# A change to a kernel

A Trainium2 kernel in Tile. Each change is traced through the code before it is run; then its result is given, and at the end why.

## The inputs

From the reference program:

~~~python
kernel_name = 'mk_cond_seq_d4_seqx_r4_36b2bd'
~~~

The reference program's inputs, by name, type and shape:

~~~text
x: float32 [64, 64, 256]
cond_256: float32 [64, 64]
L0_cond_norm_w: float32 [256, 64]
L0_cond_up_w: float32 [2048, 256]
L0_cond_down_w: float32 [256, 1024]
L1_cond_attn_gamma_w: float32 [256, 64]
L1_cond_attn_beta_w: float32 [256, 64]
L1_cond_W_q: float32 [256, 256]
L1_cond_W_k: float32 [256, 256]
L1_cond_W_v: float32 [256, 256]
L1_cond_W_o: float32 [256, 256]
L1_cond_attn_alpha_w: float32 [256, 64]
L1_cond_ffn_gamma_w: float32 [256, 64]
L1_cond_ffn_beta_w: float32 [256, 64]
L1_cond_gate_w: float32 [1024, 256]
L1_cond_hidden_w: float32 [1024, 256]
L1_cond_out_w: float32 [256, 1024]
L1_cond_out_b: float32 [256]
L1_cond_ffn_alpha_w: float32 [256, 64]
L2_cond_weight: float32 [256]
L2_cond_bias: float32 [256]
L2_cond_lin_w: float32 [256, 64]
L2_cond_lin_b: float32 [256]
L3_cond_Wd: float32 [128, 256]
L3_cond_bd: float32 [128]
L3_cond_Wu: float32 [256, 128]
L3_cond_bu: float32 [256]
L3_cond_Wdd: float32 [32768, 64]
L3_cond_bdd: float32 [32768]
L3_cond_Wdu: float32 [32768, 64]
L3_cond_bdu: float32 [32768]
~~~

## The kernel

This version passes the check below.

~~~python
from contextlib import ExitStack
import concourse.bass as bass
import concourse.tile as tile
from concourse import mybir
from concourse.masks import make_identity
from concourse._compat import with_exitstack
F32 = mybir.dt.float32
F32R = mybir.dt.float32r
BF16 = mybir.dt.bfloat16
AF = mybir.ActivationFunctionType
ALU = mybir.AluOpType
AX = mybir.AxisListType
PSUM = bass.MemoryType.PSUM
DRAM = bass.MemoryType.DRAM
P = 128
NB = 64
L = 64
D = 256
NTOK = NB * L
T = 512
NBLK = NTOK // T
BB = T // L
TT = T // P
FF = 1024
BN = 128
SEQ = ("clsxol", "2lms0", "31")
LAG = {0: [], 1: [], 2: [], 3: [0, 1]}
BW = {k: 1 for k in range(-8, 0)}
G, PTS, WL, PL = 2, 3, 3, 6
X1 = 5
MAGIC = 12582912.0
V_NORM, V_AG, V_AB, V_AA, V_FG, V_FB, V_FA, V_LIN = range(8)
@with_exitstack
def tile_kernel(ctx: ExitStack, tc, xT, x, condT, cw, upT, downT, qkvT, woT, ghT, outT_w,
                vecs, rows, g1, g2, gb, out):
    nc = tc.nc
    const = ctx.enter_context(tc.tile_pool(name="const", bufs=1))
    wts = ctx.enter_context(tc.tile_pool(name="wts", bufs=1))
    main = ctx.enter_context(tc.tile_pool(name="main", bufs=1))
    dram = ctx.enter_context(tc.tile_pool(name="dram", bufs=1, space=DRAM))
    x1d = dram.tile([NTOK, D], F32, name="x1d")
    x2d = dram.tile([NTOK, D], F32, name="x2d")
    alphad = dram.tile([3, NB, D], F32, name="alphad")
    s1d = dram.tile([2, NB, 128, BN], F32, name="s1d")
    s2d = dram.tile([2, NB, 64, D], F32, name="s2d")
    pools = {}
    side = ExitStack()
    pools["kv"] = side.enter_context(tc.tile_pool(name="kv", bufs=1, side="right"))
    phase = ExitStack()
    pools["a"] = phase.enter_context(tc.tile_pool(name="a", bufs=1))
    pools["ps"] = phase.enter_context(tc.tile_pool(name="psa", bufs=1, space=PSUM))
    pools["tags"] = dict(mm=8)
    uid = [0]
    def bank(tag):
        uid[0] += 1
        tags = pools["tags"]
        if tag not in tags:
            tag = "mm"
        return pools["ps"].tile([P, 512], F32, tag=tag, bufs=tags[tag], name=f"{tag}_{uid[0]}")
    def block(name):
        return main.tile([P, TT, D], F32, tag="x1", bufs=X1, name=name)
    def tok(ap, i):
        return ap[i * T:(i + 1) * T, :].rearrange("(t p) d -> p t d", p=P)
    def mm3(out, l, r, first, last):
        nc.tensor.matmul(out, lhsT=l[0], rhs=r[0], start=first, stop=False)
        nc.tensor.matmul(out, lhsT=l[0], rhs=r[1], start=False, stop=False)
        nc.tensor.matmul(out, lhsT=l[1], rhs=r[0], start=False, stop=last)
    def b3(ap):
        return ap.rearrange("p (b l) -> p b l", l=L)
    zero = const.tile([P, P], BF16, name="zero")
    nc.vector.memset(zero, 0.0)
    def warm(n):
        if n:
            wb = bank("mm")
            for _ in range(n):
                nc.tensor.matmul(wb, lhsT=zero, rhs=zero.unsqueeze(1).broadcast_to([P, 4, P]), start=True, stop=True)
    ident = const.tile([P, P], F32, name="ident")
    make_identity(nc, ident)
    nhalf = const.tile([P, TT], F32, name="nhalf")
    nc.gpsimd.memset(nhalf, -0.5)
    ct = const.tile([P, NB], F32, name="ct")
    for s in range(2):
        nc.sync.dma_start(out=ct[s * 64:(s + 1) * 64], in_=condT)
    gl = [pools["a"].tile([P, P], F32R, name=f"gl{k}") for k in range(2)]
    gf = main.tile([P, P], F32, tag="xg", bufs=2, name="gf")
    nc.vector.memset(gf, 0.0)
    for s in range(2):
        h = slice(s * 64, (s + 1) * 64)
        nc.vector.tensor_scalar(gf[h, h], ct[h], 0.1, None, ALU.mult)
    nc.scalar.copy(gl[0], gf)
    nc.vector.tensor_tensor(gl[1], gf, gl[0].bitcast(F32), ALU.subtract)
    cv = const.tile([P, 8, 2, NB], F32, name="cv")
    vc = const.tile([P, 7, 2], F32, name="vc")
    w2 = const.tile([P, 2], F32, name="w2")
    par = const.tile([P, 2], F32, name="par")
    def bc(v, c, i):
        return cv[:, v, c, i * BB:(i + 1) * BB].unsqueeze(2).broadcast_to([P, BB, L])
    def cond_vector(cwv):
        pb = bank("mm")
        for c in range(2):
            nc.tensor.matmul(pb[:, c * NB:(c + 1) * NB], lhsT=cwv[:, c * P:(c + 1) * P], rhs=ct[0:64],
                             start=True, stop=True)
        return pb[:, 0:2 * NB].rearrange("p (c b) -> p c b", c=2)
    def cond_norm():
        cwn = main.tile([64, D], F32, tag="st", bufs=2, name="cwn")
        nc.sync.dma_start(out=cwn, in_=cw[:, V_NORM, :])
        nc.vector.tensor_scalar(cv[:, V_NORM], cond_vector(cwn), 1.0, None, ALU.add)
    def cond_rest():
        part = const.tile([P, 1], mybir.dt.int32, name="part")
        nc.gpsimd.iota(part, pattern=[[0, 1]], base=0, channel_multiplier=1)
        pbit = const.tile([P, 1], mybir.dt.int32, name="pbit")
        nc.vector.tensor_scalar(pbit, part, 16, None, ALU.bitwise_and)
        pf = const.tile([P, 1], F32, name="pf")
        nc.vector.tensor_copy(pf, pbit)
        nc.vector.tensor_scalar(par[:, 1:2], pf, 1.0 / 16.0, None, ALU.mult)
        nc.vector.tensor_scalar(par[:, 0:1], pf, -1.0 / 16.0, 1.0, ALU.mult, ALU.add)
        nc.sync.dma_start(out=vc, in_=vecs)
        nc.vector.tensor_tensor(w2, vc[:, 1, :], vc[:, 1, :], ALU.mult)
        bo = main.tile([NB, D], F32, tag="junk", bufs=1, name="bo")
        nc.sync.dma_start(out=bo, in_=rows[0:1, :].broadcast_to([NB, D]))
        al = main.tile([NB, 3, D], F32, tag="xn", bufs=1, name="al")
        for v0 in (1, 5):
            n = min(4, 8 - v0)
            cwt = main.tile([64, 4, D], F32, tag="x1", bufs=X1, name=f"cwt{v0}")
            nc.sync.dma_start(out=cwt[:, :n], in_=cw[:, v0:v0 + n, :])
            for v in range(v0, v0 + n):
                src = cond_vector(cwt[:, v - v0])
                if v != V_LIN:
                    nc.vector.tensor_copy(cv[:, v], src)
                    continue
                th = main.tile([P, 2, NB], F32, tag="st", bufs=2, name="th")
                for c in range(2):
                    nc.scalar.activation(th[:, c], src[:, c], AF.Tanh, bias=vc[:, 3, c:c + 1])
                    nc.vector.tensor_scalar(th[:, c], th[:, c], vc[:, 2, c:c + 1], vc[:, 1, c:c + 1],
                                            ALU.add, ALU.mult)
                    nc.vector.tensor_scalar(cv[:, v, c], th[:, c], vc[:, 2, c:c + 1], None, ALU.add)
            for i, v in enumerate((V_AA, V_FA)):
                if v0 <= v < v0 + n:
                    pb = bank("mm")
                    nc.tensor.matmul(pb[:NB, :D], lhsT=ct[0:64], rhs=cwt[:, v - v0], start=True, stop=True)
                    nc.vector.tensor_copy(al[:, i], pb[:NB, :D])
        nc.vector.tensor_tensor(al[:, 2], al[:, 1], bo, ALU.mult)
        nc.gpsimd.dma_start(out=alphad.rearrange("v b d -> b v d"), in_=al)
    def split_steps(hi, lo, src, kc, n, step, eng=nc.vector):
        v = src.rearrange("(c p) n -> p c n", p=P)
        for c in range(kc):
            for j in range(0, n, step):
                uid[0] += 1
                st = main.tile([P, 512], F32, tag="st", bufs=2, name=f"st{uid[0]}")
                nc.sync.dma_start(out=st[:, :step], in_=v[:, c, j:j + step])
                nc.scalar.copy(hi[:, c, j:j + step], st[:, :step])
                eng.tensor_tensor(lo[:, c, j:j + step], st[:, :step],
                                        hi[:, c, j:j + step].bitcast(F32), ALU.subtract)
                yield True
    def two(pool, name, kc, n):
        return [pool.tile([P, kc, n], F32R, name=f"{name}{k}") for k in range(2)]
    qkv = two(wts, "qkv", 2, 3 * D)
    wo = two(wts, "wo", 2, D)
    ENG = (nc.vector, nc.vector)
    def rsqrt(ss, scale, eps, name, n=TT):
        ms = main.tile([P, TT], F32, tag="ms", bufs=2, name=f"ms_{name}")
        nc.gpsimd.tensor_scalar(ms[:, :n], ss, scale, eps, ALU.mult, ALU.add)
        rs = main.tile([P, TT], F32, tag="rs", bufs=2, name=f"rs_{name}")
        nc.gpsimd.tensor_tensor(rs[:, :n], ms[:, :n], nhalf[:, :n], ALU.pow)
        return rs
    def rms(xb, name):
        ss = main.tile([P, TT], F32, tag="ss", bufs=2, name=f"ss{name}")
        for t in range(TT):
            junk = main.tile([P, D], F32, tag="junk", bufs=1, name=f"junk{name}_{t}")
            nc.scalar.activation(junk, xb[:, t], AF.Square, accum_out=ss[:, t:t + 1])
        return rsqrt(ss, 1.0 / D, 1e-6, name)
    def parts(name):
        return [main.tile([P, 2, T], F32R, tag=k, bufs=2, name=f"{k}{name}") for k in ("xh", "xl")]
    def split(hl, c, xs, eng=nc.vector):
        nc.scalar.copy(hl[0][:, c], xs)
        eng.tensor_tensor(hl[1][:, c], xs, hl[0][:, c].bitcast(F32), ALU.subtract)
    def norm_tm(xb, name):
        rs = rms(xb, name)
        xn = main.tile([P, TT, D], F32, tag="xn", bufs=1, name=f"xn{name}")
        for t in range(TT):
            nc.vector.tensor_scalar(xn[:, t], xb[:, t], rs[:, t:t + 1], None, ALU.mult)
        return xn, parts(name)
    def norm_fm(xn, hl, i, c, vg, vb, e1=nc.vector, e2=nc.vector):
        pt = bank("mm")
        for t in range(TT):
            nc.tensor.transpose(pt[:, t * P:(t + 1) * P], xn[:, t, c * P:(c + 1) * P], ident)
        uid[0] += 1
        xg = main.tile([P, T], F32, tag="xg", bufs=2, name=f"xg{uid[0]}")
        nc.vector.tensor_tensor(b3(xg), b3(pt), bc(vg, c, i), ALU.mult)
        e1.tensor_tensor(b3(xg), b3(xg), bc(vb, c, i), ALU.add)
        split(hl, c, xg, e2)
    def load_rows(which, tag, i):
        at = pools["bc"].tile([P, TT, D], F32, tag=tag, bufs=1, name=f"rows{which}_{i}")
        for h in range(2):
            src = alphad[which, i * BB:(i + 1) * BB, :].rearrange("(t h) d -> h t d", h=2)[h:h + 1]
            nc.sync.dma_start(out=at[h * 64:(h + 1) * 64], in_=src.broadcast_to([64, TT, D]))
        return at
    gen_left = [(g, sd, k) for g, sd in ((g1, s1d), (g2, s2d)) for k in range(32)]
    gen_made = []
    gen_loaded, gen_split_ = [], []
    def gen_load():
        if gen_left:
            g, sd, k = gen_left.pop(0)
            ks = slice(k * 512, (k + 1) * 512)
            uid[0] += 1
            gt = pools["a"].tile([P, 512], F32, tag="gt", bufs=3, name=f"gt{uid[0]}")
            nc.sync.dma_start(out=gt, in_=g[:, ks])
            gen_loaded.append((gt, sd.rearrange("s b x y -> (s b) (x y)")[:, ks]))
    def gen_split():
        if gen_loaded:
            gt, dst = gen_loaded.pop(0)
            uid[0] += 1
            hl = [pools["a"].tile([P, 512], F32R, tag=f"gs{k}", bufs=2, name=f"gs{k}_{uid[0]}") for k in range(2)]
            nc.scalar.copy(hl[0], gt)
            nc.gpsimd.tensor_tensor(hl[1], gt, hl[0].bitcast(F32), ALU.subtract)
            gen_split_.append((hl, dst))
    def gen_make():
        if gen_split_:
            hl, dst = gen_split_.pop(0)
            pb = bank("gen")
            mm3(pb, gl, hl, True, True)
            gen_made.append((pb, dst))
    def gen_store():
        if gen_made:
            pb, dst = gen_made.pop(0)
            uid[0] += 1
            stg = pools["a"].tile([P, 512], F32, tag="stg", bufs=2, name=f"stg{uid[0]}")
            nc.scalar.copy(stg, pb)
            nc.gpsimd.dma_start(out=dst, in_=stg)
    def gen():
        gen_split()
        gen_make()
        gen_store()
        gen_load()
    def l0(hooks):
        pool = pools["a"]
        up = two(pool, "up", 2, 2 * FF)
        wq = pool.tile([P, 8, D], BF16, name="wq")
        sa = const.tile([P, 2], F32, name="sa")
        sb = const.tile([P, 4], F32, name="sb")
        wm = sb[:, 1:2]
        blk, til = {}, {}
        def load_up(j):
            js = slice(j * 512, (j + 1) * 512)
            st = main.tile([P, 2, 512], F32, tag="x1", bufs=X1, name=f"upst{j}")
            nc.sync.dma_start(out=st, in_=upT.rearrange("(c p) n -> p c n", p=P)[:, :, js])
            for c in range(2):
                nc.scalar.copy(up[0][:, c, js], st[:, c])
                nc.vector.tensor_tensor(up[1][:, c, js], st[:, c], up[0][:, c, js].bitcast(F32), ALU.subtract)
        def ternary():
            dv = downT.rearrange("(f p) d -> p f d", p=P)
            ones = main.tile([P, P], F32, tag="junk", bufs=1, name="ones")
            nc.gpsimd.memset(ones, 1.0)
            wd = [block(f"wd{j}") for j in range(2)]
            for j in range(2):
                nc.sync.dma_start(out=wd[j], in_=dv[:, 4 * j:4 * j + 4, :])
                wj = main.tile([P, 4, D], F32, tag="xn", bufs=1, name=f"wj{j}")
                nc.scalar.activation(wj, wd[j], AF.Abs, accum_out=sa[:, j:j + 1])
            til["wd"] = wd
            til["ones"] = ones
        def ternary_rest():
            wd, ones = til.pop("wd"), til.pop("ones")
            nc.vector.tensor_tensor(sb[:, 0:1], sa[:, 0:1], sa[:, 1:2], ALU.add)
            pb = bank("mm")
            nc.tensor.matmul(pb[:, 0:1], lhsT=ones, rhs=sb[:, 0:1], start=True, stop=True)
            nc.vector.tensor_scalar(sb[:, 1:2], pb[:, 0:1], 1.0 / (FF * D), 1e-5, ALU.mult, ALU.max)
            nc.vector.reciprocal(sb[:, 2:3], sb[:, 1:2])
            for j in range(2):
                wj = main.tile([P, 4, D], F32, tag="xn", bufs=1, name=f"wk{j}")
                nc.vector.tensor_scalar(wj, wd[j], sb[:, 2:3], MAGIC, ALU.mult, ALU.add)
                nc.vector.tensor_scalar(wj, wj, -MAGIC, 1.0, ALU.add, ALU.min)
                nc.vector.tensor_scalar(wq[:, 4 * j:4 * j + 4, :], wj, -1.0, None, ALU.max)
        def prep(i, between=None):
            xf = pool.tile([P, 2, T], F32, tag="xf", bufs=1, name=f"xf{i}")
            nc.sync.dma_start(out=xf, in_=xT.rearrange("(c p) t -> p c t", p=P)[:, :, i * T:(i + 1) * T])
            hl = parts(f"l0_{i}")
            for c in range(2):
                xs = main.tile([P, T], F32, tag="xg", bufs=2, name=f"xs{i}_{c}")
                nc.vector.tensor_tensor(b3(xs), b3(xf[:, c]), bc(V_NORM, c, i), ALU.mult)
                split(hl, c, xs)
            if between:
                between()
            xt = block(f"xt{i}")
            nc.sync.dma_start(out=xt, in_=tok(x, i))
            blk[i] = [xt, rms(xt, f"l0_{i}"), hl, None]
        def upper(n, ch):
            i, t = divmod(n, TT)
            xt, rs, (xh, xl), _ = blk[i]
            ts = slice(t * P, (t + 1) * P)
            if ch == 0:
                til[n] = pool.tile([P, FF], F32, tag="h", bufs=2, name=f"h{n}")
            h = til[n]
            pg, pv = bank("up"), bank("up")
            for dst, off in ((pg, FF), (pv, 0)):
                o = slice(off + ch * 512, off + (ch + 1) * 512)
                for c in range(2):
                    mm3(dst, (xh[:, c, ts], xl[:, c, ts]), (up[0][:, c, o], up[1][:, c, o]), c == 0, c == 1)
            g = pool.tile([P, 512], F32, tag="g", bufs=2, name=f"g{n}_{ch}")
            nc.scalar.activation(g, pg, AF.Gelu, scale=rs[:, t:t + 1])
            nc.vector.scalar_tensor_tensor(h[:, ch * 512:(ch + 1) * 512], pv, rs[:, t:t + 1], g,
                                           ALU.mult, ALU.mult)
        def quant(n):
            h = til[n]
            am = pool.tile([P, 4], F32, tag="am", bufs=4, name=f"am{n}")
            nc.vector.tensor_reduce(am[:, 0:1], h, AX.X, ALU.max, apply_absolute_value=True)
            nc.vector.tensor_scalar(am[:, 1:2], am[:, 0:1], 1e-5, 1.0 / 127.0, ALU.max, ALU.mult)
            nc.vector.reciprocal(am[:, 2:3], am[:, 1:2])
            hm = pool.tile([P, FF], F32, tag="hm", bufs=1, name=f"hm{n}")
            nc.vector.tensor_scalar(hm, h, am[:, 2:3], MAGIC, ALU.mult, ALU.add)
            q = pool.tile([P, FF], BF16, tag="q", bufs=2, name=f"q{n}")
            nc.vector.tensor_scalar(q, hm, -MAGIC, 127.0, ALU.add, ALU.min)
            qt = pool.tile([P, 8, P], BF16, tag="qt", bufs=3, name=f"qt{n}")
            nc.sync.dma_start_transpose(out=qt, in_=q)
            til[n] = (am, qt)
        def lower(n):
            i, t = divmod(n, TT)
            am, qt = til.pop(n)
            if t == 0:
                blk[i][3] = block(f"x1_{i}")
            xt, x1 = blk[i][0], blk[i][3]
            nc.vector.tensor_scalar(am[:, 3:4], am[:, 1:2], wm, None, ALU.mult)
            py = bank("mm")
            for f in range(8):
                nc.tensor.matmul(py[:, :D], lhsT=qt[:, f, :], rhs=wq[:, f, :], start=f == 0, stop=f == 7)
            nc.vector.scalar_tensor_tensor(x1[:, t], py[:, :D], am[:, 3:4], xt[:, t], ALU.mult, ALU.add)
            if t == TT - 1:
                nc.gpsimd.dma_start(out=tok(x1d, i), in_=x1)
                del blk[i]
        acts = dict(w=lambda: warm(1), W=lambda: warm(5), l=gen_load, s=gen_split, m=gen_make, o=gen_store, c=cond_norm)
        for j in range(4):
            acts[str(j)] = lambda j=j: load_up(j)
        acts["x"] = lambda: prep(0, lambda: [acts[k]() for k in SEQ[1]])
        for k in SEQ[0]:
            acts[k]()
        N = NBLK * TT
        for n in range(N + 2):
            if n < N:
                if n != 1:
                    upper(n, 0)
                    gen()
                if n == 0:
                    for k in SEQ[2]:
                        acts[k]()
                    upper(1, 0)
                    gen()
                    ternary()
                upper(n, 1)
                if n == 1:
                    ternary_rest()
                gen()
                if n % TT == 1 and n // TT + 1 < NBLK:
                    prep(n // TT + 1)
                quant(n)
            for hook in hooks.get(n, ()):
                hook()
            for j in LAG.get(n, [n - 2]):
                lower(j)
    ablk, units = {}, {}
    def a_start(i):
        x1 = block(f"ax1_{i}")
        nc.sync.dma_start(out=x1, in_=tok(x1d, i))
        ablk[i] = dict(x1=x1, n=norm_tm(x1, f"a{i}"))
    def a_norm(i, c, e1=nc.vector, e2=nc.vector):
        norm_fm(*ablk[i]["n"], i, c, V_AG, V_AB, e1, e2)
    def a_val(i, tp):
        kv, vx = pools["kv"], pools["vx"]
        xh, xl = ablk[i]["n"][1]
        pv = bank("mm")
        for u in range(2):
            ts = slice((2 * tp + u) * P, (2 * tp + u + 1) * P)
            for c in range(2):
                mm3(pv[:, u * D:(u + 1) * D], (xh[:, c, ts], xl[:, c, ts]),
                    (qkv[0][:, c, 2 * D:], qkv[1][:, c, 2 * D:]), c == 0, c == 1)
        for e in range(2):
            nc.scalar.copy(vx[:, 2 * tp:2 * tp + 2, e, :, e * 16:(e + 1) * 16],
                           pv.rearrange("p (u e h d) -> p u e h d", u=2, e=2, d=16)[:, :, e])
        if tp == 0:
            return
        vb = kv.tile([P, TT, 2, 8, 32], F32, tag="vb", bufs=2, name=f"vb{i}")
        for e in range(2):
            for h in range(2):
                nc.sync.dma_start(out=vb[e * 64:(e + 1) * 64, :, h], in_=vx[h * 64:(h + 1) * 64, :, e])
        ablk[i]["vb"] = vb
        ablk[i]["qf"] = kv.tile([P, 2, T], F32, tag="qf", bufs=2, name=f"qf{i}")
        ablk[i]["kb"] = kv.tile([P, 2, BB, 2, L], F32, tag="kb", bufs=2, name=f"kb{i}")
    def a_qk(i, m, which):
        xh, xl = ablk[i]["n"][1]
        dst = bank("mm")
        o = slice(which * D + m * P, which * D + (m + 1) * P)
        for c in range(2):
            mm3(dst, (qkv[0][:, c, o], qkv[1][:, c, o]), (xh[:, c], xl[:, c]), c == 0, c == 1)
        if which == 0:
            nc.scalar.copy(ablk[i]["qf"][:, m], dst)
        else:
            for e in range(2):
                nc.scalar.activation(ablk[i]["kb"][:, m, :, e, :], b3(dst), AF.Copy, scale=par[:, e:e + 1])
    def a_ahead(i, k):
        [lambda: a_norm(i, 0, *ENG), lambda: a_norm(i, 1, *ENG), lambda: a_val(i, 0), lambda: a_val(i, 1),
         lambda: a_qk(i, 0, 1), lambda: a_qk(i, 0, 0), lambda: a_qk(i, 1, 1), lambda: a_qk(i, 1, 0)][k]()
    def a_score(n):
        i, tp, j = n // 8, n // 4 % 2, n % 4
        pool = pools["b"]
        qf, kb = ablk[i]["qf"], ablk[i]["kb"]
        pS = bank("S")
        js = slice(32 * j, 32 * (j + 1))
        for u in range(2):
            for m in range(2):
                for h in range(2):
                    b = 4 * tp + 2 * u + h
                    nc.tensor.matmul(pS[h * 64:(h + 1) * 64, (2 * u + m) * P:(2 * u + m + 1) * P],
                                     lhsT=qf[js, m, b * L:(b + 1) * L],
                                     rhs=kb[js, m, b].rearrange("p e l -> p (e l)"),
                                     start=True, stop=True, tile_position=(32 * j, 64 * h))
        if j == 0:
            ablk[i]["rz"] = pool.tile([P, 4, 4, 2], F32, tag="rz", bufs=2, name=f"rz{n}")
        rz = ablk[i]["rz"]
        sv = b3(pS)
        mx = pool.tile([P, 2, 8], F32, tag="mx", bufs=3, name=f"mx{n}")
        nc.vector.tensor_reduce(mx[:, 0], sv, AX.X, ALU.max)
        ex = pool.tile([P, 512], F32, tag="ex", bufs=2, name=f"ex{n}")
        nc.vector.tensor_tensor(b3(ex), sv, mx[:, 0].unsqueeze(2).broadcast_to([P, 8, L]), ALU.subtract)
        pe = pool.tile([P, 512], F32, tag="pe", bufs=3, name=f"pe{n}")
        nc.scalar.activation(pe, ex, AF.Exp, scale=0.25)
        nc.vector.tensor_reduce(mx[:, 1], b3(pe), AX.X, ALU.add)
        nc.vector.reciprocal(rz[:, :, j], mx[:, 1].rearrange("p (a h) -> p a h", h=2))
        units[n] = (pe, rz)
    def a_turn(n):
        pe, rz = units[n]
        pT = bank("pT")
        for a in range(4):
            nc.tensor.transpose(pT[:, a * P:(a + 1) * P], pe[:, a * P:(a + 1) * P], ident)
        pts = pools["b"].tile([P, 512], F32, tag="pts", bufs=PTS, name=f"pts{n}")
        nc.scalar.copy(pts, pT)
        units[n] = (pts, rz)
    def a_weigh(n):
        i, tp = n // 8, n // 4 % 2
        pool = pools["b"]
        pts, rz = zip(*(units.pop(n + e) for e in range(G)))
        if n % 4 == 0:
            ablk[i]["po"] = bank("po")
        po, vb = ablk[i]["po"], ablk[i]["vb"]
        for u in range(2):
            for m in range(2):
                for h in range(2):
                    o = (2 * u + m) * P + h * 64
                    for e in range(G):
                        j = n % 4 + e
                        nc.tensor.matmul(po[32 * j:32 * (j + 1), o:o + 64],
                                         lhsT=vb[:, 2 * tp + u, h, 4 * m + j, :], rhs=pts[e][:, o:o + 64],
                                         start=True, stop=True, tile_position=(0, 32 * j))
        if (n + G) % 4:
            return
        n, rz = n + G - 1, rz[0]
        rp = pool.tile([P, 32, 16], F32, tag="rp", bufs=1, name=f"rp{n}")
        nc.scalar.copy(rp, rz.rearrange("p a j h -> p (a j h)").unsqueeze(2).broadcast_to([P, 32, 16]))
        pr = bank("mm")
        for a in range(4):
            nc.tensor.transpose(pr[:, a * P:(a + 1) * P], rp[:, 8 * a:8 * a + 8].rearrange("p h d -> p (h d)"), ident)
        of = pool.tile([P, 512], F32, tag="of", bufs=1, name=f"of{n}")
        nc.scalar.copy(of, po)
        nc.vector.tensor_tensor(of, of, pr, ALU.mult)
        oh = pool.tile([P, 512], F32R, tag="oh", bufs=3, name=f"oh{n}")
        ol = pool.tile([P, 512], F32R, tag="ol", bufs=3, name=f"ol{n}")
        nc.scalar.copy(oh, of)
        (nc.vector if n == 8 * NBLK - 1 else nc.gpsimd).tensor_tensor(ol, of, oh.bitcast(F32), ALU.subtract)
        units[n] = (oh, ol)
    def a_project(n):
        i, tp = n // 8, n // 4 % 2
        oh, ol = (o.rearrange("p (u c q) -> p u c q", u=2, c=2) for o in units.pop(n))
        if tp == 0:
            ablk[i]["x2"] = block(f"ax2_{i}")
        x1, at, x2 = ablk[i]["x1"], ablk[i]["at"], ablk[i]["x2"]
        py = bank("mm")
        for u in range(2):
            for c in range(2):
                mm3(py[:, u * D:(u + 1) * D], (oh[:, u, c], ol[:, u, c]), (wo[0][:, c], wo[1][:, c]),
                    c == 0, c == 1)
        dst = x2[:, 2 * tp:2 * tp + 2]
        nc.vector.tensor_tensor(dst, py.rearrange("p (t d) -> p t d", d=D), at[:, 2 * tp:2 * tp + 2], ALU.mult)
        nc.gpsimd.tensor_tensor(dst, dst, x1[:, 2 * tp:2 * tp + 2], ALU.add)
        if tp == 1:
            nc.gpsimd.dma_start(out=tok(x2d, i), in_=x2)
            del ablk[i]
    fblk, fun = {}, {}
    def f_start(i):
        x2 = block(f"fx2_{i}")
        nc.sync.dma_start(out=x2, in_=tok(x2d, i))
        fblk[i] = dict(x2=x2, n=norm_tm(x2, f"f{i}"))
    def f_norm(i, c):
        norm_fm(*fblk[i]["n"], i, c, V_FG, V_FB)
    def f_rows(i):
        fblk[i]["at"] = load_rows(1, "alpha", i)
        ab = load_rows(2, "ab", i)
        x2 = fblk[i]["x2"]
        for tp in range(TT // 2):
            s = slice(2 * tp, 2 * tp + 2)
            nc.gpsimd.tensor_tensor(x2[:, s], x2[:, s], ab[:, s], ALU.add)
    def f_products(n):
        i, f = divmod(n, 8)
        gh = pools["gh"]
        xh, xl = fblk[i]["n"][1]
        pg, pv = bank("gh"), bank("gh")
        for dst, off in ((pg, 0), (pv, FF)):
            o = slice(off + f * P, off + (f + 1) * P)
            for c in range(2):
                mm3(dst, (gh[0][:, c, o], gh[1][:, c, o]), (xh[:, c], xl[:, c]), c == 0, c == 1)
        return pg, pv
    def f_keep(n):
        kv = pools["kv"]
        if n == 0:
            fun["room"] = (kv.tile([P, 4, T], F32, tag="kb", bufs=2, name="keep0"),
                           kv.tile([P, 2, T], F32, tag="qf", bufs=2, name="keep1"))
        room = fun["room"]
        fun[n] = (room[0][:, 2 * n], room[0][:, 2 * n + 1]) if n < 2 else (room[1][:, 0], room[1][:, 1])
        for dst, src in zip(fun[n], f_products(n)):
            nc.scalar.copy(dst, src)
    def f_inner(n):
        pool = pools["b"]
        pg, pv = fun.pop(n) if n in fun else f_products(n)
        sg = pool.tile([P, T], F32, tag="pe", bufs=3, name=f"sg{n}")
        nc.scalar.activation(sg, pg, AF.Silu)
        hh = pool.tile([P, T], F32, tag="ex", bufs=2, name=f"hh{n}")
        nc.vector.tensor_tensor(hh, pv, sg, ALU.mult)
        h_hi = pool.tile([P, T], F32R, tag="oh", bufs=3, name=f"hhi{n}")
        nc.scalar.copy(h_hi, hh)
        h_lo = pool.tile([P, T], F32R, tag="ol", bufs=3, name=f"hlo{n}")
        nc.vector.tensor_tensor(h_lo, hh, h_hi.bitcast(F32), ALU.subtract)
        fun[n] = (h_hi, h_lo)
    def f_outer(n):
        i, f = divmod(n, 8)
        h_hi, h_lo = fun.pop(n)
        wout = pools["wout"]
        if f == 0:
            fblk[i]["acc"] = [bank("acc") for _ in range(2)]
        acc = fblk[i]["acc"]
        for t in range(TT):
            ts = slice(t * P, (t + 1) * P)
            mm3(acc[t // 2][:, (t % 2) * D:(t % 2 + 1) * D], (h_hi[:, ts], h_lo[:, ts]),
                (wout[0][:, f], wout[1][:, f]), f == 0 and t % 2 == 0, f == 7 and t % 2 == 1)
    def f_residual(i):
        pool = pools["c"]
        B = fblk[i]
        x2, at = B["x2"], B["at"]
        x3 = block(f"x3_{i}")
        st = pool.tile([P, TT, 6], F32, tag="bst", bufs=2, name=f"bst{i}")
        mv = pool.tile([P, TT, 2], F32, tag="bmv", bufs=2, name=f"bmv{i}")
        for tp in range(TT // 2):
            s = slice(2 * tp, 2 * tp + 2)
            nc.vector.tensor_tensor(x3[:, s], B["acc"][tp].rearrange("p (t d) -> p t d", d=D), at[:, s], ALU.mult)
        for tp in range(TT // 2):
            s = slice(2 * tp, 2 * tp + 2)
            nc.vector.tensor_tensor(x3[:, s], x3[:, s], x2[:, s], ALU.add)
            for t in (2 * tp, 2 * tp + 1):
                nc.vector.bn_stats(st[:, t], x3[:, t])
                nc.vector.bn_aggr(mv[:, t], st[:, t])
        rs = rsqrt(mv[:, :, 1], 1.0, 1e-5, f"ln{i}")
        for t in range(TT):
            nc.vector.tensor_scalar(x3[:, t], x3[:, t], mv[:, t, 0:1], rs[:, t:t + 1], ALU.subtract, ALU.mult)
        fblk[i] = dict(x3=x3)
    def f_weights(i):
        pool = pools["c"]
        fblk[i]["wd"], fblk[i]["wu"] = [], []
        for k in range(2):
            bs = slice(i * BB + 4 * k, i * BB + 4 * k + 4)
            wd = pool.tile([P, 4, 2, BN], F32, tag="wd", bufs=4, name=f"wd{i}_{k}")
            for c in range(2):
                nc.sync.dma_start(out=wd[:, :, c, :], in_=s1d[c, bs].rearrange("b d n -> d b n"))
            wu = pool.tile([P, 4, D], F32, tag="wu", bufs=4, name=f"wu{i}_{k}")
            for s in range(2):
                nc.sync.dma_start(out=wu[s * 64:(s + 1) * 64], in_=s2d[s, bs].rearrange("b n d -> n b d"))
            bias = pools["bias"]
            for w, row in ((wd.rearrange("p b c n -> p b (c n)"), bias[:, 0]), (wu, bias[:, 1])):
                nc.gpsimd.tensor_tensor(w, w, row.unsqueeze(1).broadcast_to([P, 4, D]), ALU.add)
            fblk[i]["wd"].append(wd)
            fblk[i]["wu"].append(wu)
    def f_adapt(i, c):
        B = fblk[i]
        if c == 0:
            B["x4"] = pools["c"].tile([P, 2, T], F32, tag="x4", bufs=2, name=f"x4_{i}")
        pt = bank("mm")
        for t in range(TT):
            nc.tensor.transpose(pt[:, t * P:(t + 1) * P], B["x3"][:, t, c * P:(c + 1) * P], ident)
        nc.vector.scalar_tensor_tensor(b3(B["x4"][:, c]), b3(pt), w2[:, c:c + 1], bc(V_LIN, c, i),
                                       ALU.mult, ALU.add)
    def f_down(i):
        B = fblk[i]
        pd = bank("mm")
        for b in range(BB):
            bl = slice(b * L, (b + 1) * L)
            for c in range(2):
                for s in range(2):
                    nc.tensor.matmul(pd[s * 64:(s + 1) * 64, bl], lhsT=B["wd"][b // 4][:, b % 4, c, s * 64:(s + 1) * 64],
                                     rhs=B["x4"][:, c, bl], start=c == 0, stop=c == 1, tile_position=(0, 64 * s))
        B["dn"] = pools["c"].tile([P, T], F32, tag="dn", bufs=1, name=f"dn{i}")
        nc.scalar.activation(B["dn"], pd, AF.Relu, bias=vc[:, 5, 0:1])
    def f_up(i):
        B = fblk.pop(i)
        yo = pools["c"].tile([P, 2, T], F32, tag="yo", bufs=1, name=f"yo{i}")
        for c in range(2):
            pu = bank("mm")
            for b in range(BB):
                bl = slice(b * L, (b + 1) * L)
                for s in range(2):
                    o = c * P + s * 64
                    nc.tensor.matmul(pu[s * 64:(s + 1) * 64, bl], lhsT=B["wu"][b // 4][:, b % 4, o:o + 64],
                                     rhs=B["dn"][:, bl], start=True, stop=True, tile_position=(0, 64 * s))
            nc.vector.scalar_tensor_tensor(yo[:, c], pu, vc[:, 4, c:c + 1], B["x4"][:, c], ALU.add, ALU.add)
            nc.sync.dma_start(out=out[c * P:(c + 1) * P, i * T:(i + 1) * T], in_=yo[:, c])
    def f_last(i):
        pool = pools["c"]
        B = fblk.pop(i)
        x2, at = B["x2"], B["at"]
        x3 = block(f"x3_{i}")
        H = T // 2
        st = pool.tile([P, TT, 6], F32, tag="bst", bufs=2, name=f"bst{i}")
        mv = pool.tile([P, TT, 2], F32, tag="bmv", bufs=2, name=f"bmv{i}")
        x4 = pool.tile([P, 2, T], F32, tag="x4", bufs=2, name=f"x4_{i}")
        rss = []
        for k in range(2):
            s = slice(2 * k, 2 * k + 2)
            nc.vector.tensor_tensor(x3[:, s], B["acc"][k].rearrange("p (t d) -> p t d", d=D), at[:, s], ALU.mult)
            nc.vector.tensor_tensor(x3[:, s], x3[:, s], x2[:, s], ALU.add)
            for t in (2 * k, 2 * k + 1):
                nc.vector.bn_stats(st[:, t], x3[:, t])
                nc.vector.bn_aggr(mv[:, t], st[:, t])
            rss.append(rsqrt(mv[:, s, 1], 1.0, 1e-5, f"ln{i}_{k}", 2))
        f_down(i - 1)
        f_up(i - 1)
        dn = pool.tile([P, T], F32, tag="dn", bufs=1, name=f"dn{i}")
        yo = pool.tile([P, 2, T], F32, tag="yo", bufs=1, name=f"yo{i}")
        for k in range(2):
            hs = slice(k * H, (k + 1) * H)
            for u in range(2):
                t = 2 * k + u
                nc.vector.tensor_scalar(x3[:, t], x3[:, t], mv[:, t, 0:1], rss[k][:, u:u + 1], ALU.subtract, ALU.mult)
            pt = bank("gh")
            for c in range(2):
                for u in range(2):
                    nc.tensor.transpose(pt[:, c * H + u * P:c * H + (u + 1) * P],
                                        x3[:, 2 * k + u, c * P:(c + 1) * P], ident)
            for c in range(2):
                nc.vector.scalar_tensor_tensor(
                    b3(x4[:, c, hs]), b3(pt[:, c * H:(c + 1) * H]), w2[:, c:c + 1],
                    cv[:, V_LIN, c, i * BB + 4 * k:i * BB + 4 * k + 4].unsqueeze(2).broadcast_to([P, 4, L]),
                    ALU.mult, ALU.add)
        for k in range(2):
            hs = slice(k * H, (k + 1) * H)
            pd = bank("mm")
            for b in range(4):
                bl = slice((4 * k + b) * L, (4 * k + b + 1) * L)
                for c in range(2):
                    for s in range(2):
                        nc.tensor.matmul(pd[s * 64:(s + 1) * 64, b * L:(b + 1) * L],
                                         lhsT=B["wd"][k][:, b, c, s * 64:(s + 1) * 64], rhs=x4[:, c, bl],
                                         start=c == 0, stop=c == 1, tile_position=(0, 64 * s))
            nc.scalar.activation(dn[:, hs], pd[:, :H], AF.Relu, bias=vc[:, 5, 0:1])
            pu = bank("gh")
            for b in range(4):
                bl = slice((4 * k + b) * L, (4 * k + b + 1) * L)
                for c in range(2):
                    for s in range(2):
                        o = c * P + s * 64
                        nc.tensor.matmul(pu[s * 64:(s + 1) * 64, c * H + b * L:c * H + (b + 1) * L],
                                         lhsT=B["wu"][k][:, b, o:o + 64], rhs=dn[:, bl],
                                         start=True, stop=True, tile_position=(0, 64 * s))
            for c in range(2):
                nc.vector.scalar_tensor_tensor(yo[:, c, hs], pu[:, c * H:(c + 1) * H], vc[:, 4, c:c + 1],
                                               x4[:, c, hs], ALU.add, ALU.add)
                nc.sync.dma_start(out=out[c * P:(c + 1) * P, i * T + k * H:i * T + (k + 1) * H], in_=yo[:, c, hs])
    vx = pools["vx"] = pools["kv"].tile([P, TT, 2, 8, 32], F32, name="vx")
    nc.gpsimd.memset(vx, 0.0)
    w_steps = [s for a in ((qkv[0], qkv[1], qkvT, 2, 3 * D, 256), (wo[0], wo[1], woT, 2, D, 256)) for s in (split_steps(*a),)]
    def weights():
        for s in w_steps:
            if next(s, None):
                return
    hooks = {4: [cond_rest]}
    for n in range(8, 16):
        hooks[n] = [weights]
    last = NBLK * TT
    hooks[last - 5] = [lambda: a_start(0)]
    hooks[last - 3] = [lambda: a_norm(0, 0), lambda: a_norm(0, 1)]
    hooks[last - 2] = [lambda: a_start(1)]
    hooks[last - 1] = [lambda: a_ahead(0, 2), lambda: a_ahead(0, 3), lambda: a_ahead(0, 4)]
    hooks[last] = [lambda: a_norm(1, 0), lambda: a_ahead(0, 5), lambda: a_norm(1, 1), lambda: a_ahead(0, 6), lambda: a_ahead(0, 7)]
    l0(hooks)
    phase.close()
    fw = ctx.enter_context(tc.tile_pool(name="fw", bufs=1, reuse_waits="tile"))
    pools["b"] = pools["bc"] = ctx.enter_context(tc.tile_pool(name="b", bufs=1, reuse_waits="tile"))
    phase = ExitStack()
    pools["ps"] = phase.enter_context(tc.tile_pool(name="psb", bufs=1, space=PSUM, reuse_waits="tile"))
    pools["tags"] = dict(S=2, pT=2, po=1, mm=3)
    pools["gh"] = two(fw, "gh", 2, 2 * FF)
    pools["wout"] = two(fw, "wout", 8, D)
    WE = nc.vector
    w_steps[:] = [split_steps(*pools["gh"], ghT, 2, 2 * FF, 512, WE), split_steps(*pools["wout"], outT_w, 8, D, 256, WE)]
    N = NBLK * 8
    KEPT = 3
    FN, FK, FI = (0, 1), (6, 9, 10), (N + 3, N + 4, N + 5)
    for n in range(N + 7):
        i, k = divmod(n, 8)
        if n < N:
            a_score(n)
            if i + 1 < NBLK:
                if n > 1:
                    a_ahead(i + 1, k)
            elif k in FN:
                f_norm(0, FN.index(k))
            if k == 3:
                if i + 2 < NBLK:
                    a_start(i + 2)
                elif i + 2 == NBLK:
                    f_start(0)
            if k == 5:
                ablk[i]["at"] = load_rows(0, "alpha", i)
            if 12 <= n < 44:
                weights()
        warm(BW.get(n - N, 0))
        if 0 <= n - 2 < N:
            a_turn(n - 2)
        if 0 <= n - WL < N and (n - WL + 1) % G == 0:
            a_weigh(n - WL - G + 1)
        if 0 <= n - PL < N and (n - PL) % 4 == 3:
            a_project(n - PL)
        if n - N + 8 in FK:
            f_keep(FK.index(n - N + 8))
        if n in FI:
            f_inner(FI.index(n))
    side.close()
    phase.close()
    pools["c"] = ctx.enter_context(tc.tile_pool(name="c", bufs=1, side="right", reuse_waits="tile"))
    pools["ps"] = ctx.enter_context(tc.tile_pool(name="psc", bufs=1, space=PSUM, reuse_waits="tile"))
    pools["tags"] = dict(acc=2, gh=4, mm=2)
    bias = pools["bias"] = pools["c"].tile([P, 2, D], F32, name="bias")
    gbt = main.tile([P, 4, D], F32, tag="xn", bufs=1, name="gbt")
    nc.sync.dma_start(out=gbt, in_=gb)
    for k in range(2):
        nc.vector.scalar_tensor_tensor(bias[:, k], gbt[:, 2 * k + 1], 0.1, gbt[:, 2 * k], ALU.mult, ALU.add)
    for n in range(N + 2):
        i, f = divmod(n, 8)
        if KEPT <= n < N:
            f_inner(n)
        if n == N:
            f_weights(NBLK - 1)
        f_outer(n - 2) if n >= 2 else None
        if f == 1 and 0 < i < NBLK:
            f_residual(i - 1)
            f_weights(i - 1)
        if i == NBLK:
            continue
        if f == 3:
            f_rows(i)
            if i + 1 < NBLK:
                f_start(i + 1)
        if i + 1 < NBLK and f in (5, 6):
            f_norm(i + 1, f - 5)
        if i > 0:
            if f in (4, 5):
                f_adapt(i - 1, f - 4)
            if f == 6 and i + 1 < NBLK:
                f_down(i - 1)
            if f == 7 and i + 1 < NBLK:
                f_up(i - 1)
    f_last(NBLK - 1)
def kernel(x, cond_256, L0_cond_norm_w, L0_cond_up_w, L0_cond_down_w, L1_cond_attn_gamma_w,
           L1_cond_attn_beta_w, L1_cond_W_q, L1_cond_W_k, L1_cond_W_v, L1_cond_W_o,
           L1_cond_attn_alpha_w, L1_cond_ffn_gamma_w, L1_cond_ffn_beta_w, L1_cond_gate_w,
           L1_cond_hidden_w, L1_cond_out_w, L1_cond_out_b, L1_cond_ffn_alpha_w, L2_cond_weight,
           L2_cond_bias, L2_cond_lin_w, L2_cond_lin_b, L3_cond_Wd, L3_cond_bd, L3_cond_Wu,
           L3_cond_bu, L3_cond_Wdd, L3_cond_bdd, L3_cond_Wdu, L3_cond_bdu):
    import numpy as np
    import concourse.bacc as bacc
    from concourse.bass_utils import run_bass_kernel_spmd
    def col(v):
        v = np.asarray(v)
        if v.shape[0] == P:
            return np.stack([v, v], axis=1)
        return v.reshape(2, P).T
    xa = np.asarray(x).reshape(NTOK, D)
    cws = [L0_cond_norm_w, L1_cond_attn_gamma_w, L1_cond_attn_beta_w, L1_cond_attn_alpha_w,
           L1_cond_ffn_gamma_w, L1_cond_ffn_beta_w, L1_cond_ffn_alpha_w, L2_cond_lin_w]
    wv = np.asarray(L1_cond_W_v).reshape(8, 2, 16, D).transpose(1, 0, 2, 3).reshape(D, D)
    qkvT = np.concatenate([np.asarray(L1_cond_W_q).T, np.asarray(L1_cond_W_k).T, wv.T], axis=1)
    ghT = np.concatenate([np.asarray(L1_cond_gate_w).T, np.asarray(L1_cond_hidden_w).T], axis=1)
    vecs = np.stack([col(v) for v in (L1_cond_out_b, L2_cond_weight, L2_cond_bias, L2_cond_lin_b,
                                      L3_cond_bu, L3_cond_bd, L3_cond_bu)], axis=1)
    def gmat(w, n0, n1):
        wt = np.asarray(w).reshape(n0, n1, 64).transpose(2, 1, 0).reshape(64, 2, n0 * n1 // 2)
        return wt.transpose(1, 0, 2).reshape(P, n0 * n1 // 2)
    down = [np.asarray(b).reshape(BN, 2, P).transpose(2, 1, 0).reshape(P, D) for b in (L3_cond_Wd, L3_cond_bdd)]
    upw = [np.asarray(b).reshape(D, BN).T for b in (L3_cond_Wu, L3_cond_bdu)]
    arrays = {
        "xT": xa.T, "x": xa, "condT": np.asarray(cond_256).T,
        "cw": np.stack([np.asarray(w).T for w in cws], axis=1),
        "upT": np.asarray(L0_cond_up_w).T, "downT": np.asarray(L0_cond_down_w).T,
        "qkvT": qkvT, "woT": np.asarray(L1_cond_W_o).T, "ghT": ghT,
        "outT_w": np.asarray(L1_cond_out_w).T, "vecs": vecs,
        "rows": np.asarray(L1_cond_out_b).reshape(1, D),
        "g1": gmat(L3_cond_Wdd, BN, D), "g2": gmat(L3_cond_Wdu, D, BN),
        "gb": np.stack(down + upw, axis=1),
    }
    arrays = {k: np.ascontiguousarray(v) for k, v in arrays.items()}
    nc = bacc.Bacc("TRN2", target_bir_lowering=False, num_devices=1)
    args = {k: nc.dram_tensor(f"in_{k}", v.shape, mybir.dt.from_np(v.dtype), kind="ExternalInput").ap()
            for k, v in arrays.items()}
    args["out"] = nc.dram_tensor("out_y", (D, NTOK), F32, kind="ExternalOutput").ap()
    with tile.TileContext(nc) as tc:
        tile_kernel(tc, **args)
    r = run_bass_kernel_spmd(nc, [{f"in_{k}": v for k, v in arrays.items()}], core_ids=[0])
    got = r.results[0]["out_y"]
    return np.ascontiguousarray(np.asarray(got).T.reshape(NB, L, D))
~~~

## The check

Each version is built for the chip and then run in the instruction-level simulator with its race detector on. The run must end, and the outputs must be finite and agree with the reference within bounds. A version can fail by a data race, a semaphore race, a deadlock, NaN or inf, wrong values, a read of memory that it has not written, or a refusal by the build. The simulator fills memory that was never written with NaN and refuses most reads of bytes that still belong to an earlier tile. Tile gives a tile its slot at its first write; tiles of one tag take their slots in the order in which the code first writes them, while other ready work may be reordered; a deadlock over slots is found when the kernel is built.

## Change 1, to the kernel above

~~~diff
--- before.py
+++ after.py
@@ -23,9 +23,8 @@
 TT = T // P
 FF = 1024
 BN = 128
-SEQ = ("clsxol", "2lms0", "31")
+SEQ = ("cx20ytgulsl", "", "31ms")
 LAG = {0: [], 1: [], 2: [], 3: [0, 1]}
-BW = {k: 1 for k in range(-8, 0)}
 G, PTS, WL, PL = 2, 3, 3, 6
 X1 = 5
 MAGIC = 12582912.0
@@ -67,28 +66,22 @@
         nc.tensor.matmul(out, lhsT=l[1], rhs=r[0], start=False, stop=last)
     def b3(ap):
         return ap.rearrange("p (b l) -> p b l", l=L)
-    zero = const.tile([P, P], BF16, name="zero")
-    nc.vector.memset(zero, 0.0)
-    def warm(n):
-        if n:
-            wb = bank("mm")
-            for _ in range(n):
-                nc.tensor.matmul(wb, lhsT=zero, rhs=zero.unsqueeze(1).broadcast_to([P, 4, P]), start=True, stop=True)
     ident = const.tile([P, P], F32, name="ident")
     make_identity(nc, ident)
     nhalf = const.tile([P, TT], F32, name="nhalf")
     nc.gpsimd.memset(nhalf, -0.5)
     ct = const.tile([P, NB], F32, name="ct")
-    for s in range(2):
-        nc.sync.dma_start(out=ct[s * 64:(s + 1) * 64], in_=condT)
+    nc.sync.dma_start(out=ct[0:64], in_=condT)
     gl = [pools["a"].tile([P, P], F32R, name=f"gl{k}") for k in range(2)]
-    gf = main.tile([P, P], F32, tag="xg", bufs=2, name="gf")
-    nc.vector.memset(gf, 0.0)
-    for s in range(2):
-        h = slice(s * 64, (s + 1) * 64)
-        nc.vector.tensor_scalar(gf[h, h], ct[h], 0.1, None, ALU.mult)
-    nc.scalar.copy(gl[0], gf)
-    nc.vector.tensor_tensor(gl[1], gf, gl[0].bitcast(F32), ALU.subtract)
+    def gen_start():
+        nc.sync.dma_start(out=ct[64:128], in_=condT)
+        gf = main.tile([P, P], F32, tag="st", bufs=2, name="gf")
+        nc.gpsimd.memset(gf, 0.0)
+        for s in range(2):
+            h = slice(s * 64, (s + 1) * 64)
+            nc.vector.tensor_scalar(gf[h, h], ct[h], 0.1, None, ALU.mult)
+        nc.scalar.copy(gl[0], gf)
+        nc.vector.tensor_tensor(gl[1], gf, gl[0].bitcast(F32), ALU.subtract)
     cv = const.tile([P, 8, 2, NB], F32, name="cv")
     vc = const.tile([P, 7, 2], F32, name="vc")
     w2 = const.tile([P, 2], F32, name="w2")
@@ -270,22 +263,32 @@
                 nc.vector.tensor_scalar(wj, wd[j], sb[:, 2:3], MAGIC, ALU.mult, ALU.add)
                 nc.vector.tensor_scalar(wj, wj, -MAGIC, 1.0, ALU.add, ALU.min)
                 nc.vector.tensor_scalar(wq[:, 4 * j:4 * j + 4, :], wj, -1.0, None, ALU.max)
-        def prep(i, between=None):
-            xf = pool.tile([P, 2, T], F32, tag="xf", bufs=1, name=f"xf{i}")
-            nc.sync.dma_start(out=xf, in_=xT.rearrange("(c p) t -> p c t", p=P)[:, :, i * T:(i + 1) * T])
-            hl = parts(f"l0_{i}")
-            for c in range(2):
-                xs = main.tile([P, T], F32, tag="xg", bufs=2, name=f"xs{i}_{c}")
-                nc.vector.tensor_tensor(b3(xs), b3(xf[:, c]), bc(V_NORM, c, i), ALU.mult)
-                split(hl, c, xs)
-            if between:
-                between()
-            xt = block(f"xt{i}")
+        def prep_x(i, part=None):
+            if part in (None, 0):
+                xf = pool.tile([P, 2, T], F32, tag="xf", bufs=1, name=f"xf{i}")
+                xs = [main.tile([P, T], F32, tag="xg", bufs=2, name=f"xs{i}_{c}") for c in range(2)]
+                blk[i] = [None, None, parts(f"l0_{i}"), None, xf, xs]
+            xf, xs = blk[i][4:]
+            hl = blk[i][2]
+            t0, t1 = {None: (0, T), 0: (0, P), 1: (P, T)}[part]
+            ts = slice(t0, t1)
+            nc.sync.dma_start(out=xf[:, :, ts], in_=xT.rearrange("(c p) t -> p c t", p=P)[:, :, i * T + t0:i * T + t1])
+            for c in range(2):
+                g = cv[:, V_NORM, c, (i * T + t0) // L:(i * T + t1) // L]
+                nc.vector.tensor_tensor(b3(xs[c][:, ts]), b3(xf[:, c, ts]),
+                                        g.unsqueeze(2).broadcast_to([P, (t1 - t0) // L, L]), ALU.mult)
+                nc.scalar.copy(hl[0][:, c, ts], xs[c][:, ts])
+                nc.vector.tensor_tensor(hl[1][:, c, ts], xs[c][:, ts], hl[0][:, c, ts].bitcast(F32), ALU.subtract)
+        def prep_t(i):
+            xt = blk[i][0] = block(f"xt{i}")
             nc.sync.dma_start(out=xt, in_=tok(x, i))
-            blk[i] = [xt, rms(xt, f"l0_{i}"), hl, None]
+            blk[i][1] = rms(xt, f"l0_{i}")
+        def prep(i):
+            prep_x(i)
+            prep_t(i)
         def upper(n, ch):
             i, t = divmod(n, TT)
-            xt, rs, (xh, xl), _ = blk[i]
+            xt, rs, (xh, xl) = blk[i][:3]
             ts = slice(t * P, (t + 1) * P)
             if ch == 0:
                 til[n] = pool.tile([P, FF], F32, tag="h", bufs=2, name=f"h{n}")
@@ -326,16 +329,16 @@
             if t == TT - 1:
                 nc.gpsimd.dma_start(out=tok(x1d, i), in_=x1)
                 del blk[i]
-        acts = dict(w=lambda: warm(1), W=lambda: warm(5), l=gen_load, s=gen_split, m=gen_make, o=gen_store, c=cond_norm)
+        acts = dict(l=gen_load, s=gen_split, m=gen_make, o=gen_store, c=cond_norm)
         for j in range(4):
             acts[str(j)] = lambda j=j: load_up(j)
-        acts["x"] = lambda: prep(0, lambda: [acts[k]() for k in SEQ[1]])
+        acts.update(g=gen_start, x=lambda: prep_x(0, 0), y=lambda: prep_x(0, 1), t=lambda: prep_t(0), u=lambda: upper(0, 0))
         for k in SEQ[0]:
             acts[k]()
         N = NBLK * TT
         for n in range(N + 2):
             if n < N:
-                if n != 1:
+                if n > 1:
                     upper(n, 0)
                     gen()
                 if n == 0:
@@ -350,6 +353,8 @@
                 gen()
                 if n % TT == 1 and n // TT + 1 < NBLK:
                     prep(n // TT + 1)
+                if n == 6:
+                    gen()
                 quant(n)
             for hook in hooks.get(n, ()):
                 hook()
@@ -715,7 +720,6 @@
                 ablk[i]["at"] = load_rows(0, "alpha", i)
             if 12 <= n < 44:
                 weights()
-        warm(BW.get(n - N, 0))
         if 0 <= n - 2 < N:
             a_turn(n - 2)
         if 0 <= n - WL < N and (n - WL + 1) % G == 0:
~~~

### Trace

1. The hunks in order.
- `SEQ` becomes `("cx20ytgulsl", "", "31ms")`, and `BW` goes.
- `zero` and `warm` go. `ct` gets only its rows 0:64 up front. `gf` moves into `gen_start`, from tag `xg` to tag `st`, with its memset on gpsimd.
- `prep` splits into `prep_x` (optional token parts 0:128 and 128:512; tags `xf`, `xg`, `xh`, `xl`) and `prep_t` (tags `x1`, `junk`, `ss`, `ms`, `rs`). `blk[i]` grows to six entries.
- `upper` unpacks `blk[i][:3]`.
- `acts` gains g, x, y, t, u and loses w, W.
- The loop tests `n > 1`, and `n == 6` adds one `gen()`.
- `warm(BW.get(...))` leaves the attention loop (PSUM tag `mm`).

2. Names. `zero` was used only by `warm`. `warm` was used by the two `acts` entries and the attention loop, all removed. `BW` had one use. `SEQ[1]` now has no reader. `BF16` still serves `wq`, `q` and `qt`. No dangling name is left.

3. Is `ct` read before it is written? `cond_vector` takes `rhs=ct[0:64]`, loaded at the top; `cond_rest` uses `lhsT=ct[0:64]`. Rows 64:128 are read only by `gf[h, h], ct[h]` with s=1, after `nc.sync.dma_start(out=ct[64:128], in_=condT)` inside the same function. Tile orders the DMA ahead of that read. Both operands start at partition 64, so the quadrants agree.

4. `gf` in tag `st`: other tiles there are up to [P,512] F32, 2 KiB, and `gf` needs 512 B. The earlier user is `cwn`, so two slots hold both. The memset covers all of [P,P] before the two diagonal blocks and before `nc.scalar.copy(gl[0], gf)`. Outside `gen_start`, `gl` is first read by `gen_make`, action m, which sits in `SEQ[2]`; g is in `SEQ[0]`. The write precedes the read.

5. Run `SEQ[0]`.
- c writes `cv[:, V_NORM]`.
- x makes `xf`, two `xs`, `xh` and `xl`, then handles tokens 0:128: `g = cv[:, V_NORM, c, 0:2]`, broadcast to [P,2,64], against `b3` of 128 columns, which is [P,2,64].
- 2 and 0 load `up` columns 1024:1536 and 0:512.
- y handles 128:512: `cv` 2:8, six blocks, 384 columns.
- t loads `xt0` and sets `blk[0][0]` and `blk[0][1]`.
- g follows, then u runs `upper(0, 0)`.

That last call reads `up` at FF+0:512 (j=2) and 0:512 (j=0), `xh[:, c, 0:128]` from part 0, and `rs` from t. All were written before.

6. The middle and last trips use `prep(i)` with part None. `(i*512)//64` to `(i*512+512)//64` is 8i to 8i+8, eight blocks; for i=7 this is 56:64, within NB=64. The DMA covers `i * T + 0` to `i * T + 512`, as before.

7. Could tag `xg` run out, since both `xs` now stay live together over x and y? `bufs=2`, and the first writes are xs[0] then xs[1]. Nothing between x and y uses `xg`: load_up uses `x1`, and `gf` has left that tag. Later preps need two slots, freed once the last `tensor_tensor` of the previous pair is done, and none of those readers depends on a later `xg` tile. No cycle.

8. Tag `x1`, 5 slots, first-write order: upst2, upst0, xt0, upst3, upst1, wd0, wd1. The old order was the same (2 and 0 in `between`, then xt0, then 3, 1, ternary). Then xt1 and x1_0: live at once are xt0, wd0, wd1, xt1 at most before `ternary_rest` frees wd. Tag `junk`, one slot: the `rms` of block 0 comes before `ones`, and `prep(1)` comes after `ternary_rest` at n=1. That is sound.

9. `blk` unpacking: `lower` reads `blk[i][0]` and writes index 3, initially None; `xf, xs = blk[i][4:]` takes exactly two. `xt = blk[i][0] = block(...)` binds both.

10. `upper` coverage. At n=0: u did (0,0) earlier; after 3 and 1 come `upper(1, 0)` and `upper(0, 1)`. The latter reads columns 1536:2048 (j=3) and 512:1024 (j=1), loaded by then. At n=1 only `upper(1, 1)` runs, then `quant(1)`. From n=2 both halves run. Every `h` half is filled, and h0 and h1 fit `bufs=2`.

11. Do the generated weights all reach DRAM? `gen_left` has 64 items. `SEQ[0]` ends l, s, l: one split, one loaded. `SEQ[2]` does m, s: one made, one split, none loaded. Calls of `gen()`: n=0 two, n=1 one, n=2 to 31 two each (60), n=6 one more: 64. Call 1 splits nothing, makes item 2, stores item 1, loads item 3. Call 2 splits and makes 3, stores 2, loads 4. Call k stores item k. Call 63 makes 64, and call 64 stores it. The count closes exactly, and it would fall one short without the `n == 6` call.

12. Slots for this pipeline: `gt` has at most two pending of 3; `gs` two of 2 before call 1; one bank stays in `gen_made`, with up to two `upper` banks and one new bank, against 8 in `mm`. At n=6 two consecutive calls store an old item each time; `stg` has two slots, freed by the DMAs. No wait points backwards.

13. Removing `warm` drops matmuls nobody read. In the attention phase it only takes requests away from the three `mm` banks, and no data passed through those requests. `start=True` there cleared bits only in its own bank, so no other group relied on it.

14. Space shrinks by `zero`, 256 B per partition; no tag grows.

15. Forecast: a pass. The riskiest new access is the last generated chunk of `s2d`, read by `f_weights`; `if n == 6: gen()` supplies its store. Next is the split `xf`/`xs` path, closed by `{None: (0, T), 0: (0, P), 1: (P, T)}`, which covers all 512 columns before their readers. What remains is the builder's behaviour on the reordered start.

Verdict before the run: it passes the check (chance of passing: 92 in 100).

### Result

The version passed the check.

## Why change 1 passed

A near version produced NaN or inf:

~~~text
NonfiniteError: s2d_70 has 2048 nan elements, 3.125%
~~~

From that version to this one:

~~~diff
--- before.py
+++ after.py
@@ -354,4 +354,6 @@
                 if n % TT == 1 and n // TT + 1 < NBLK:
                     prep(n // TT + 1)
+                if n == 6:
+                    gen()
                 quant(n)
             for hook in hooks.get(n, ()):
~~~

The place most likely to break is the last generated chunk. `gen_left` holds 64 items, and call k of `gen()` stores item k, because `SEQ` now has no `o` and its leftover is one made and one split item. The loop gives two calls at n=0 (`if n > 1` skips the top one), one at n=1 and 60 for n=2 to 31: 63. The lines `if n == 6:` and `gen()` supply the 64th, which stores item 64, chunk k=31 of `g2`.

The near version lacks only those lines, so item 64 is made but never stored. Chunk 31 covers 512 of the 16384 columns of each row of `s2d`. A load of `s2d[s, bs]` takes 4 × 64 × 256 = 65536 elements, of which 4 × 512 = 2048 are missing: 3.125%, both numbers of the message. The name `s2d_70` in the message is likely the tile `s2d`, and the two counts fit one such load of it.

The deciding rule comes from the code (the count of calls) and from the check, which states that never-written memory is NaN. The first kernel was protected by `o` in its `SEQ[0]` and by a top call at n=0: one item stored early, then 64 calls.

On a chip. No chip run of this version is shown, and a pass in the simulator leaves that open.

The trace in hindsight. The forecast was right. No step that bears on the result is false; step 1 only misstates that `acts` gains x, since the first kernel already had `acts["x"]` and the change redefines it. Step 11 decided it: its counts of 2, 1, 60 and 1 recount to 64, and its remark that the total falls one short without the `n == 6` call is exactly the near version's fault. The result settles the doubt left in step 15 about the builder's treatment of the reordered start, and supports steps 7, 8 and 12 on slots. Those steps argued from printed lines; none rested on left-out code.

To carry over. When the start or the trip conditions of a software-pipelined producer change, recount its load, split, make and store calls against the number of items, and confirm that the last item's store is reached.
